# A change to a kernel

A Trainium2 kernel in raw Bass. Each change is traced through the code before it is run; then its result is given, and at the end why.

## The inputs

From the reference program:

~~~python
kernel_name = 'mk_seq_postln_d1_jaxref_r8_3d908b'
~~~

The reference program's inputs, by name, type and shape:

~~~text
L0_attn_x: float32 [4, 1024, 128]
L0_attn_ln_w: float32 [128]
L0_attn_ln_b: float32 [128]
L0_attn_W_in: float32 [128, 512]
L0_attn_conv_w: float32 [256, 1, 4]
L0_attn_conv_b: float32 [256]
L0_attn_W_xproj: float32 [256, 136]
L0_attn_W_dt: float32 [8, 256]
L0_attn_b_dt: float32 [256]
L0_attn_A_log: float32 [256, 64]
L0_attn_D: float32 [256]
L0_attn_W_out: float32 [256, 128]
L0_ffn_router_w: float32 [4, 128, 4]
L0_ffn_router_b: float32 [4, 4]
L0_ffn_ln_g: float32 [4, 4, 128]
L0_ffn_ln_b: float32 [4, 4, 128]
L0_ffn_w1: float32 [4, 4, 128, 512]
L0_ffn_b1: float32 [4, 4, 512]
L0_ffn_w2: float32 [4, 4, 512, 128]
L0_ffn_b2: float32 [4, 4, 128]
~~~

## The kernel

This version passes the check below. Parts that the changes do not touch are left out, as marked.

~~~python
from contextlib import ExitStack
import numpy as np
import concourse.bass as bass
from concourse import mybir
B, L, H = 4, 1024, 128
DI, N, R, KC = 256, 64, 8, 4
NL, E, F = 4, 4, 512
P = 128
HALVES = DI // P
BP = B // 2
TC = 128
NCH = BP * (L // TC)
DB = 128
NBLK = DI // DB
CB = 512 // TC
QD = 2 * CB
NQ = DB // QD
NP = DB // CB
PARTS = 3
RI = 16
ROWS = PARTS * 2 * RI
NRT = NP // RI
CPT = 4
SEG = TC + 1
TS = TC // 64
NT = NCH * TS
TT = 512
NIT = BP * (L // TT)
EPS = 1e-5
IBLK = 544
GT = 4
NG = NT // GT
SLOTS = NCH // BP + 1
def build(nc, x, vecs, chan, a_log, ident, sel, w_in, w_xproj, w_dt, w_out,
# ... lines 35 to 38 left out
    ALU = mybir.AluOpType
    ACT = mybir.ActivationFunctionType
    AX = mybir.AxisListType
    rows_d = nc.dram_tensor("rows_d", (NIT, 2, DI // 64, ROWS, CB, TT), bf16).ap()
    bc_d = nc.dram_tensor("bc_d", (NIT, 2, P, TT), fp32).ap()
    x1_d = nc.dram_tensor("x1_d", (NCH, P, TS, H), fp32).ap()
    u_d = nc.dram_tensor("u_d", (NIT, 2, DI, TT), fp32).ap()
    sz_d = nc.dram_tensor("sz_d", (NIT, 2, DI, TT), fp32).ap()
    ctx = ExitStack()
    with ctx:
        def sb(name, shape, dt=fp32):
            return ctx.enter_context(nc.sbuf_tensor(name, shape, dt))
        def sem(name):
            return ctx.enter_context(nc.semaphore(name))
        PS = ctx.enter_context(nc.psum_tensor("PS", [P, 8, 512], fp32))
        ident_s = sb("ident_s", [P, P])
        selb = sb("selb", [ROWS, RI * P], bf16)
        vecs_s = sb("vecs_s", [P, 2])
        chan_s = sb("chan_s", [P, HALVES, KC + 3])
        A_s = sb("A_s", [P, DI])
# ... lines 59 to 67 left out
        euler = sb("euler", [P, 1])
        ARENA = 36200
        arena = sb("arena", [P, ARENA])
        BEHIND = 11100
        with nc.sbuf_tensor("behind", [P, BEHIND], fp32) as behind:
# ... lines 73 to 76 left out
        def shaped(v, shape):
            if len(shape) == 2:
                v = v.rearrange("p (a b) -> p a b", b=shape[1])
            elif len(shape) == 3:
                v = v.rearrange("p (a b c) -> p a b c", b=shape[1], c=shape[2])
            elif len(shape) == 4:
                v = v.rearrange("p (a b c d) -> p a b c d", b=shape[1], c=shape[2], d=shape[3])
            return v
        def carve(n):
            at_[0] += n
            assert at_[0] <= limit[0], at_[0]
            return space[0][:, at_[0] - n:at_[0]]
        def take(*shape):
            return shaped(carve(int(np.prod(shape))), shape)
        def take_bf16(*shape):
            return shaped(carve(int(np.prod(shape)) // 2).bitcast(bf16), shape)
        at_[0] = 0
        xt = take(2, 4, H)
# ... lines 95 to 121 left out
        G = take(HALVES, TS * P)
# ... lines 123 to 127 left out
        rs_m = take(TS)
        at_[0] = 0
        space[0], limit[0] = behind, BEHIND
        dA = take(2, QD * SEG)
# ... lines 132 to 134 left out
        sel_t = behind[:, at_[0]:at_[0] + RI * P]
        cd = take(TS * 4, IBLK)
# ... lines 137 to 139 left out
        w1g = take(2, E, F)
        w1p = parts_w1[:].rearrange("p (l w e f) -> p l w e f", l=2, w=2, e=E)
# ... lines 142 to 144 left out
        X = take(NT, H)
# ... lines 146 to 151 left out
        lgt = take(GT, E)
        mx = take(GT)
        ex = take(GT, E)
# ... lines 155 to 174 left out
        p_var = sem("p_var")
        p_rs = sem("p_rs")
# ... lines 177 to 180 left out
        weights = sem("weights")
        a_start = sem("a_start")
        zeroed = sem("zeroed")
        prepared = sem("prepared")
        a_x = [sem(f"a_x{i}") for i in range(2)]
# ... lines 186 to 192 left out
        a_pad = sem("a_pad")
# ... lines 194 to 222 left out
        scan_done = sem("scan_done")
        slot_ready = sem("slot_ready")
        carried = sem("carried")
        y_done = sem("y_done")
# ... lines 227 to 238 left out
        f_g = sem("f_g")
# ... lines 240 to 245 left out
        f_lg = sem("f_lg")
        f_link = sem("f_link")
        f_rt = sem("f_rt")
# ... lines 249 to 256 left out
        f_upper = sem("f_upper")
        f_wp = sem("f_wp")
# ... lines 259 to 270 left out
        CARRY0, Y0, EV0, POST0, FIN0, DU0, X0, LG0, XH0 = NBLK, 2, 2, 1, 1, 1, 16, 1, 1
        A_STORES = 2 * (2 + 1)
        ROW_STORES = 2 * PARTS * 2
        F_LOADS = 16 * (E + 2)
        FS0, FY0 = NG * E, 2 * NG * E
        P_LINKS = 3
        HIDDEN = (0, 1, 6)
        LEAD = 0
        P_SUM, SUM_PARTS, P_EVACUATE = 4, 24, 30
        P_TURN, Q_GATE, P_PROJECT, Q_STATS, P_STORE = 1, 2, 11, 6, 22
        block = ctx.enter_context(nc.Block())
        def run_layers(eng, begin, step):
            def layer(at_layer, following):
                step(at_layer, 0, 0, None, True)
                with eng.Fori(0, NG // 2 - 1) as g2:
                    for gp in range(2):
                        step(at_layer, g2 * 2 + gp + 1, 1 - gp, None, True)
                step(at_layer, NG - 1, 1, following, following is not None)
            begin((0, 0, 0))
            layer((0, 0, 0), (1, 0, 1))
            with eng.Fori(1, NL // 2) as l2:
                layer((l2 * 2 - 1, l2 - 1, 1), (l2 * 2, l2, 0))
                layer((l2 * 2, l2, 0), (l2 * 2 + 1, l2, 1))
            layer((NL - 1, NL // 2 - 1, 1), None)
        def apart(eng):
            eng.sem_inc(passed, 1)
        def tokens(v, m, s):
            pair, c = m // (NCH // BP), m % (NCH // BP)
            return v[bass.ds(pair * 2, 2), bass.ds(c * TC + s * 64, 64), :].rearrange("b t h -> t b h")
        def load_bc(eng, m):
            for b in range(2):
                eng.dma_start(bc[N * b:N * b + N, bass.ds(m % 2 * 2 * TC, 2 * TC)].rearrange("n (i t) -> n i t", t=TC),
                              bc_d[m // CPT, b, :, bass.ds(m % CPT * TC, TC)].rearrange("(i n) t -> n i t", n=N)
                              ).then_inc(bc_in, 16)
        def load_rows(eng, m, kk):
            for v in range(2):
                for g in range(NRT):
                    eng.dma_start(rows[0:ROWS, kk, v * NRT + g, :].rearrange("r (j t) -> r j t", t=TC),
                                  rows_d[m // CPT, v, kk * NRT + g, :, :, bass.ds(m % CPT * TC, TC)]
                                  ).then_inc(rows_in[kk], 16)
        def seg(v):
            return v.rearrange("p (c s) -> p c s", s=SEG)
        def run_blocks(eng, emit, tail):
            emit(0, 0, 0, 0)
            for kk in range(1, NBLK):
                emit(0, kk, 1, 0)
            with eng.Fori(1, NCH) as m:
                for kk in range(NBLK):
                    emit(m, kk, 1, int(kk == 1))
            tail(NCH - 1)
        @block.sync
        def _(sp):
            for dst, src in ((ident_s[:], ident), (sel_t[0:ROWS, :], sel), (vecs_s[:], vecs),
                             (chan_s[:], chan), (A_s[:], a_log),
                             (win_s, w_in), (wx_s, w_xproj.rearrange("(h p) n -> p h n", p=P)),
                             (wdt_s[0:R, :], w_dt), (wout_s[:], w_out.rearrange("(h p) n -> p h n", p=P)),
                             (rw_s[:], router_w), (rb_s[:], router_b), (g_s[:], ln_g), (lb_s[:], ln_b),
                             (b1_s[:], b1)):
                sp.dma_start(dst, src).then_inc(weights, 16)
            def load_x(pair, half, bb):
                sp.dma_start(xt[:, bb], x[bass.ds(pair * 2 + bb, 1), half * TT:(half + 1) * TT, :]
                             .rearrange("b (s p) h -> p (b s) h", p=P)).then_inc(a_x[bb], 16)
            for bb in range(2):
                load_x(0, 0, bb)
            with sp.Fori(0, BP) as bp:
                for half in range(2):
                    it = bp * 2 + half
                    m0 = bp * 8 + half * CPT
                    for bb in range(2):
                        sp.wait_ge(a_xn, 2 * it + bb + 1)
                        load_x((bp + half) % BP, 1 - half, bb)
                    for bb in range(2):
                        sp.wait_ge(a_sz, 2 * it + bb + 1)
                        sp.wait_ge(a_u, 2 * it + bb + 1)
                        apart(sp)
                        for dram, s in ((u_d, u_s), (sz_d, sz_s)):
                            sp.dma_start(dram[it, bb].rearrange("(h p) t -> p h t", p=P), s[:, bb]
                                         ).then_inc(a_stored, 16)
                    for bb in range(2):
                        sp.wait_ge(a_bc, 2 * it + bb + 1)
                        apart(sp)
                        sp.dma_start(bc_d[it, bb], bc_t[:, bb]).then_inc(a_stored, 16)
# ... lines 353 to 363 left out
            for bb in range(2):
                sp.wait_ge(a_x[bb], 16 * NIT + 16)
            sp.wait_ge(a_stored, NIT * 16 * A_STORES + 16)
            sp.sem_inc(a_end, 1)
            sp.wait_ge(a_end, 4)
            sp.wait_ge(a_rows, NIT * 16 * ROW_STORES + 16)
            def emit(m, kk, before, post):
                blk = m * NBLK + kk
                if before:
                    sp.wait_ge(du_ready, (blk - 1) * NP + DU0)
# ... lines 374 to 379 left out
                if kk == 1:
                    sp.wait_ge(post_done, m + POST0)
                    apart(sp)
                    for i, dram in enumerate((u_d, sz_d)):
                        for h in range(HALVES):
                            sp.dma_start(usz[:, i, h, :, :], dram[m // CPT, :, h * P:(h + 1) * P,
                                                                  bass.ds(m % CPT * TC, TC)]
                                         .rearrange("b p t -> p b t")).then_inc(post_in, 16)
                    for s in range(TS):
                        sp.dma_start(xres[:, s, :], tokens(x, m, s)).then_inc(post_in, 16)
            run_blocks(sp, emit, lambda m: None)
            sp.wait_ge(y_done, NCH * NBLK - 1 + Y0)
            sp.wait_ge(carried, NCH * NBLK - 1 + CARRY0)
            sp.wait_ge(x1_out, 16 * (NCH - 1) + X0)
            chunks = lambda v, lo, hi: v.rearrange("p (m s) h -> p m (s h)", s=TS)[:, lo:hi]
            stored = lambda lo, hi: x1_d[lo:hi].rearrange("m p s h -> p m (s h)")
            sp.dma_start(chunks(X, 0, NCH - 1), stored(0, NCH - 1)).then_inc(x_in, 16)
            with sp.Fori(0, NL // 2) as l2:
                for lp in range(2):
# ... lines 399 to 405 left out
                    sp.dma_start(b2_s[:, lp], b2[l]).then_inc(f_w[lp], 16)
            sp.wait_ge(x1_out, 16 * NCH + X0)
            sp.dma_start(chunks(X1, 0, NCH), stored(0, NCH)).then_inc(x_in, 16)
            with sp.Fori(0, NG // 2) as g2:
                for gp in range(2):
                    g = g2 * 2 + gp
                    sp.wait_ge(f_fin, g + 1 + FIN0)
                    apart(sp)
                    for s in range(GT):
                        sp.dma_start(tokens(out, g * (GT // TS) + s // TS, s % TS), xo[:, gp, s, :]
                                     ).then_inc(f_out[gp], 16)
            sp.wait_ge(f_out[0], 8 * NT + 64)
            sp.wait_ge(f_out[1], 8 * NT + 64)
        @block.gpsimd
        def _(pool):
            nc.gpsimd.memset(xi[:, :, :, 0:KC - 1], 0.0).then_inc(a_pad, 1)
            nc.gpsimd.memset(carry[:], 0.0).then_inc(zeroed, 1)
            nc.gpsimd.memset(neg_half[:], -0.5).then_inc(zeroed, 1)
            nc.gpsimd.memset(euler[:], float(np.e)).then_inc(zeroed, 1)
            pool.wait_ge(zeroed, 3)
            def rsqrt(rs, asked, answered, count):
                pool.wait_ge(asked, count)
                nc.gpsimd.tensor_tensor(rs, rs, neg_half[:, 0:rs.shape[-1]], ALU.pow).then_inc(answered, 1)
                pool.wait_ge(answered, count)
                apart(pool)
            nc.gpsimd.memset(dA, 0.0).then_inc(prepared, 1)
            pool.wait_ge(prepared, 3)
            nc.gpsimd.memset(cd, 0.0).then_inc(zeroed, 1)
            pool.wait_ge(zeroed, 4)
            pool.sem_inc(a_stored, 16)
            pool.sem_inc(a_rows, 16)
            pool.sem_inc(a_p3, 2)
            pool.sem_inc(a_rl, 2)
            pool.sem_inc(a_tp, 2)
            pool.sem_inc(carried, CARRY0)
            pool.sem_inc(y_done, Y0)
            pool.sem_inc(evacuated, EV0)
            pool.sem_inc(post_done, POST0)
            pool.sem_inc(du_ready, DU0)
            pool.sem_inc(x1_out, X0)
            pool.sem_inc(post_t, 1)
            pool.sem_inc(f_lg, LG0)
            pool.sem_inc(f_xhT, XH0)
            pool.sem_inc(f_y, FY0)
            pool.sem_inc(f_gelu, 3)
            pool.sem_inc(f_fin, FIN0)
            pool.sem_inc(f_out[0], 64)
            pool.sem_inc(f_out[1], 64)
            for bb in range(2):
                rsqrt(rs_a[:, bb], a_var, a_rs, bb + 1)
            with pool.Fori(0, BP) as bp:
                for half in range(2):
                    it = bp * 2 + half
                    for bb in range(2):
                        rsqrt(rs_a[:, bb], a_var, a_rs, 2 * it + bb + 3)
                    for bb in range(2):
                        pool.wait_ge(a_p2, 2 * it + bb + 1)
                        nc.gpsimd.tensor_tensor(part[bb][2], rest[:, bb], part[bb][1], ALU.subtract).then_inc(a_p3, 1)
            pool.wait_ge(a_p3, 2 * NIT + 2)
            pool.wait_ge(a_end, 4)
            def emit(m, kk, before, post):
                blk = m * NBLK + kk
                if kk == 1:
                    pool.wait_ge(y_done, blk - 1 + Y0)
                    pool.wait_ge(bc_in, 32 * (m + 1))
                    pool.wait_ge(carried, blk + CARRY0)
                    for b in range(2):
                        dst = cd[64 * b:64 * b + 64].rearrange("p g (i s) -> p g i s", s=34)[:, :, :, b]
                        src = bc[64 * b:64 * b + 64, bass.ds(m % 2 * 2 * TC + TC, TC)].rearrange(
                            "p (g i) -> p g i", i=16)
                        nc.gpsimd.tensor_copy(dst, src).then_inc(c_spread, 1)
                    pool.wait_ge(c_spread, 2 * m + 2)
                pool.wait_ge(carried, blk - NBLK + 1 + CARRY0)
                slot = m % (NCH // BP)
                for q in range(NQ):
                    if before or q > 1:
                        pool.wait_ge(scan_done, blk * NQ + q - 1)
                    nc.gpsimd.tensor_copy(seg(dB[:, q % 2])[:, :, 0],
                                          carry[:, slot, kk * DB + q * QD:kk * DB + (q + 1) * QD]
                                          ).then_inc(slot_ready, 1)
                    if post and q == Q_STATS + 2:
                        rsqrt(rs_m, p_var, p_rs, m)
                pool.wait_ge(scan_done, blk * NQ + NQ)
                nc.gpsimd.tensor_copy(carry[:, slot + 1, kk * DB:(kk + 1) * DB],
                                      seg(hb[:, kk])[:, :, TC]).then_inc(carried, 1)
            run_blocks(pool, emit, lambda m: rsqrt(rs_m, p_var, p_rs, m + 1))
            def stage_exp(n):
                pool.wait_ge(f_lg, n + 1 + LG0)
                nc.gpsimd.tensor_tensor(ex, euler[:].unsqueeze(2).broadcast_to([P, GT, E]), lgt, ALU.pow
                                        ).then_inc(f_rt, 1)
            def prepare(l, pair, lp):
                pool.wait_ge(f_w[lp], F_LOADS * (pair + 1))
                pool.wait_ge(f_y, NG * E * (l + 1))
                for e in range(E):
                    nc.gpsimd.tensor_tensor(w1g[:, lp, e], w1_s[:, lp, e],
                                            g_s[:, bass.ds(l * E + e, 1)].broadcast_to([P, F]), ALU.mult
                                            ).then_inc(f_g, 1)
            def begin(first_layer):
                prepare(*first_layer)
                rsqrt(rs_f, f_var, f_rs, 1)
                stage_exp(0)
            def step(layer, g, gp, new, more):
                n = layer[0] * NG + g
                if more:
                    rsqrt(rs_f, f_var, f_rs, n + 2)
                if new:
                    prepare(*new)
                if more:
                    stage_exp(n + 1)
                if isinstance(layer[0], int) and layer[0] == NL - 1 and not (isinstance(g, int) and g == 0):
                    rsqrt(rs_o, o_var, o_rs, g)
            run_layers(pool, begin, step)
            rsqrt(rs_o, o_var, o_rs, NG)
        @block.scalar
        def _(act):
            act.wait_ge(weights, 16 * 14)
            nc.scalar.activation(A_s[:], A_s[:], ACT.Exp).then_inc(a_start, 1)
            with act.Fori(0, BP) as bp:
                for half in range(2):
                    it = bp * 2 + half
                    for bb in range(2):
                        act.wait_ge(a_tp, 2 * it + bb + 3)
# ... lines 528 to 569 left out
            act.sem_inc(a_end, 1)
            act.wait_ge(prepared, 3)
            def evacuate(m, kk):
                act.wait_ge(y_done, m * NBLK + kk + 1 + Y0)
                if kk == 0:
                    act.wait_ge(post_t, m + 1)
                nc.scalar.activation(ysb[:, :, kk * DB:(kk + 1) * DB],
                                     PS[:, 4 + kk, 0:TS * DB].rearrange("p (s d) -> p s d", d=DB),
                                     ACT.Identity).then_inc(evacuated, 1)
            def store_x1(m):
                act.wait_ge(post_done, m + 1 + POST0)
                act.dma_start(x1_d[m], x1c).then_inc(x1_out, 16)
            def emit(m, kk, before, post):
                blk = m * NBLK + kk
                for p in range(NP):
                    q = p // 2
                    if p % 2 == 0 and (before or q > 1):
                        act.wait_ge(scan_done, blk * NQ + q - 1)
                    act.wait_ge(arg_ready, blk * NP + p + 1)
                    for j in range(CB):
# ... lines 590 to 597 left out
                    if post and p == P_STORE:
                        store_x1(m - 1)
            def tail(m):
                evacuate(m, NBLK - 1)
                store_x1(m)
            run_blocks(act, emit, tail)
            def step(layer, g, gp, new, more):
                l, pair, lp = layer
                n = l * NG + g
                if isinstance(g, int) and g == 0:
                    act.wait_ge(f_bias, l + 1)
                for e in range(E):
                    act.wait_ge(f_y, FY0 + E * n + e - 1)
                    for c in range(GT):
                        act.wait_ge(f_h, E * GT * n + GT * e + c + 1)
                        nc.scalar.activation(hT[:, e % 2, c], PS[:, HIDDEN[(GT * e + c) % 3], :], ACT.Gelu,
                                             bias=bias1[:, lp, e * GT + c:e * GT + c + 1]
                                             ).then_inc(f_gelu, 1)
            run_layers(act, lambda first_layer: None, step)
        @block.tensor
        def _(pe):
            pe.wait_ge(weights, 16 * 14)
            with pe.Fori(0, BP) as bp:
                for half in range(2):
# ... lines 622 to 658 left out
            def sum_states(m, kk, part):
                if part == 0:
                    blk = m * NBLK + kk
                    pe.wait_ge(scan_done, (blk + 1) * NQ)
                    pe.wait_ge(evacuated, blk - 1 + EV0)
                    if kk == 0:
# ... lines 665 to 671 left out
                if part == SUM_PARTS - 1:
                    last.then_inc(y_done, 1)
            def turn(m):
                pe.wait_ge(evacuated, (m + 1) * NBLK + EV0)
                for h in range(HALVES):
                    for s in range(TS):
                        last = nc.tensor.transpose(PS[:, 6, (h * TS + s) * P:(h * TS + s + 1) * P],
                                                   ysb[:, s, h * P:(h + 1) * P], ident_s[:])
                last.then_inc(post_t, 1)
            def project(m):
                pe.wait_ge(g_done, m + 1)
                for s in range(TS):
                    for h in range(HALVES):
                        last = nc.tensor.matmul(PS[:, 7, s * P:(s + 1) * P], G[:, h, s * P:(s + 1) * P],
                                                wout_s[:, h], start=(h == 0), stop=(h == 1))
                last.then_inc(out_ready, 1)
            def spread_delta(blk, kk, p, reused):
                if reused:
                    pe.wait_ge(exp_done, blk * NP + p - 1)
                i, g = p % RI, p // RI
                nc.tensor.matmul(PS[:, p % 2, :], selb[:, i * P:(i + 1) * P], rows[0:ROWS, kk, g, :],
                                 start=True, stop=True).then_inc(arg_ready, 1)
            def spread_du(blk, kk, p, reused):
                if reused:
                    pe.wait_ge(mult_done, blk * NP + p - 1)
                i, g = p % RI, p // RI
                nc.tensor.matmul(PS[:, 2 + p % 2, :], selb[:, i * P:(i + 1) * P], rows[0:ROWS, kk, NRT + g, :],
                                 start=True, stop=True).then_inc(du_ready, 1)
            def emit(m, kk, before, post):
                blk = m * NBLK + kk
                pe.wait_ge(rows_in[kk], 64 * m + 64)
                for p in range(NP):
# ... lines 704 to 712 left out
                    if before and 0 <= p - P_SUM < SUM_PARTS:
                        sum_states(m if kk else m - 1, 1 - kk, p - P_SUM)
            def tail(m):
                for p in range(NP - LEAD, NP):
                    spread_du(m * NBLK + NBLK - 1, NBLK - 1, p, 1)
                for part in range(SUM_PARTS):
                    sum_states(m, NBLK - 1, part)
                turn(m)
                project(m)
            run_blocks(pe, emit, tail)
            def stage_xt(n):
                pe.wait_ge(f_xg, n + 1)
                pe.wait_ge(f_lg, n + LG0)
                for s in range(GT):
                    last = nc.tensor.transpose(PS[:, 4, s * P:(s + 1) * P], xg[:, s], ident_s[:])
                last.then_inc(f_xT, 1)
            def stage_xh(n):
                pe.wait_ge(f_xn, n + 1)
                for s in range(GT):
                    last = nc.tensor.transpose(PS[:, 5, s * P:(s + 1) * P], xhs[:, s], ident_s[:])
                last.then_inc(f_xhT, 1)
            def stage_route(n, l, gp):
                pe.wait_ge(f_xTs, n + 1)
                for s in range(GT):
                    last = nc.tensor.matmul(PS[:, 4, s * E:(s + 1) * E], xTs[:, gp, s * P:(s + 1) * P],
                                            rw_s[:, bass.ds(l * E, E)], start=True, stop=True)
                last.then_inc(f_lm, 1)
            def stage_ct(n, gp):
                pe.wait_ge(f_cw, n + 1)
                for s in range(GT):
                    last = nc.tensor.transpose(PS[0:E, 5, s * P:(s + 1) * P], comb[:, gp, s * E:(s + 1) * E],
                                               ident_s[:])
                last.then_inc(f_ct, 1)
            def stage_b2(n, lp, gp):
                pe.wait_ge(f_cts, n + 1)
                for s in range(GT):
                    last = nc.tensor.matmul(PS[:, 7, s * P:(s + 1) * P], combT[0:E, gp, s * P:(s + 1) * P],
                                            b2_s[0:E, lp], start=True, stop=True)
                last.then_inc(f_yb, 1)
            def bias_of_offset(l, pair, lp):
                pe.wait_ge(f_w[lp], F_LOADS * (pair + 1))
                for ec in range(E * GT):
                    e, c = ec // GT, ec % GT
                    last = nc.tensor.matmul(PS[:, 4, ec:ec + 1], w1_s[:, lp, e, c * P:(c + 1) * P],
                                            lb_s[:, bass.ds(l * E + e, 1)], start=True, stop=True)
                last.then_inc(f_bp, 1)
                pe.wait_ge(f_bias, l + 1)
            def first(n, lp, gp, e):
                for c in range(GT):
                    i = E * GT * n + GT * e + c
                    pe.wait_ge(f_gelu, i + (3 if e == c == 0 else 1))
                    for part_w, part_x in ((0, 0), (0, 1), (1, 0)):
                        last = nc.tensor.matmul(PS[:, HIDDEN[(GT * e + c) % 3], :],
                                                w1p[:, lp, part_w, e, c * P:(c + 1) * P],
                                                xhT[:, gp, part_x],
                                                start=(part_w + part_x == 0), stop=(part_w == 1))
                    last.then_inc(f_h, 1)
            def second(n, lp, e):
                pe.wait_ge(f_gelu, E * GT * n + GT * e + GT + 3)
                pe.wait_ge(f_sum, FS0 + E * n + e - 1)
                for s in range(GT):
                    for c in range(GT):
                        last = nc.tensor.matmul(PS[:, 2 + e % 2, s * P:(s + 1) * P], hT[:, e % 2, c, s * P:(s + 1) * P],
                                                w2_s[:, lp, e * GT + c], start=(c == 0), stop=(c == GT - 1))
                last.then_inc(f_y, 1)
            def begin(first_layer):
                pe.wait_ge(f_lg, LG0)
                bias_of_offset(*first_layer)
                stage_xt(0)
                stage_xh(0)
                stage_route(0, 0, 0)
                stage_ct(0, 0)
                stage_b2(0, 0, 0)
                pe.wait_ge(f_xhTs, 1)
            def step(layer, g, gp, new, more):
                l, pair, lp = layer
                n = l * NG + g
                next_l, _, next_lp = new or layer
                if isinstance(g, int) and g == 0:
                    pe.wait_ge(f_wp, l * E + E)
                pe.wait_ge(f_xhTs, n + 1)
                first(n, lp, gp, 0)
                if new:
                    pe.wait_ge(f_lg, n + 1 + LG0)
                    bias_of_offset(*new)
                if more:
                    stage_xt(n + 1)
                first(n, lp, gp, 1)
                if more:
                    stage_xh(n + 1)
                second(n, lp, 0)
                if more:
                    stage_route(n + 1, next_l, 1 - gp)
                first(n, lp, gp, 2)
                second(n, lp, 1)
                first(n, lp, gp, 3)
                second(n, lp, 2)
                if more:
                    stage_ct(n + 1, 1 - gp)
                second(n, lp, 3)
                if more:
                    stage_b2(n + 1, next_lp, 1 - gp)
            run_layers(pe, begin, step)
        @block.vector
        def _(dve):
            def moments(link, links, src, st, mv, rs, tiles, asked):
                for s in range(tiles):
                    last = nc.vector.bn_stats(st[:, s, :], src(s))
                last.then_inc(link, 1)
                dve.wait_ge(link, links + 1)
                apart(dve)
                for s in range(tiles):
                    last = nc.vector.bn_aggr(mv[:, s, :], st[:, s, :])
                last.then_inc(link, 1)
                dve.wait_ge(link, links + 2)
                nc.vector.tensor_scalar(rs, mv[:, :, 1], EPS, None, ALU.add).then_inc(asked, 1)
            def scaled(src, mv, rs, dst, tiles):
                for s in range(tiles):
                    last = nc.vector.tensor_scalar(dst(s), src(s), mv[:, s, 0:1], rs[:, s:s + 1],
                                                   ALU.subtract, ALU.mult)
                return last
            def normalise(link, links, src, st, mv, rs, dst, tiles, asked, answered, count):
                moments(link, links, src, st, mv, rs, tiles, asked)
                dve.wait_ge(answered, count)
                return scaled(src, mv, rs, dst, tiles)
            dve.wait_ge(weights, 16 * 14)
            dve.wait_ge(a_start, 1)
            nc.vector.tensor_scalar(A_s[:], A_s[:], -1.0, None, ALU.mult).then_inc(prepared, 1)
            nc.vector.tensor_copy(selb[:], sel_t[0:ROWS, :]).then_inc(prepared, 1)
            dve.wait_ge(a_pad, 1)
            def normalise_x(it):
                for bb in range(2):
                    dve.wait_ge(a_x[bb], 16 * it + 16)
                    moments(a_link, (2 * it + bb) * 2, lambda s: xt[:, bb, s], st_a[:, bb], mv_a[:, bb],
                            rs_a[:, bb], 4, a_var)
                dve.wait_ge(a_tp, 2 * it + 2)
                for bb in range(2):
                    dve.wait_ge(a_rs, 2 * it + bb + 1)
                    scaled(lambda s: xt[:, bb, s], mv_a[:, bb], rs_a[:, bb], lambda s: xn[:, bb, s], 4
                           ).then_inc(a_xn, 1)
            normalise_x(0)
            with dve.Fori(0, BP) as bp:
                for half in range(2):
                    it = bp * 2 + half
                    for bb in range(2):
                        dve.wait_ge(a_xi, 2 * it + bb + 1)
                        for t in range(KC):
                            for h in range(HALVES):
                                tap = chan_s[:, h, t:t + 1]
                                if t == 0:
                                    last = nc.vector.tensor_scalar(conv[:, bb, h], xi[:, bb, h, t:t + TT], tap, None,
                                                                   ALU.mult)
                                else:
                                    last = nc.vector.scalar_tensor_tensor(conv[:, bb, h], xi[:, bb, h, t:t + TT], tap,
                                                                          conv[:, bb, h], ALU.mult, ALU.add)
                            if t < KC - 1:
                                last.then_inc(a_tap, 1)
                                dve.wait_ge(a_tap, (2 * it + bb) * (KC - 1) + t + 1)
                            else:
                                last.then_inc(a_conv, 1)
                        dve.wait_ge(a_conv, 2 * (2 * it + bb) + 1)
                        pad = xi[:, bb, :, 0:KC - 1]
                        if half == 0:
                            nc.vector.tensor_copy(pad, xi[:, bb, :, TT:]).then_inc(a_conv, 1)
                        else:
                            nc.vector.memset(pad, 0.0).then_inc(a_conv, 1)
# ... lines 879 to 888 left out
                    for bb in range(2):
                        dve.wait_ge(a_mag, 4 * it + 3 + bb)
                        nc.vector.tensor_scalar(one_p[:, bb], mag[:, bb], 1.0, None, ALU.add).then_inc(a_onep, 1)
                    for bb in range(2):
                        dve.wait_ge(a_onep, 2 * it + bb + 1)
                        nc.vector.scalar_tensor_tensor(slip[:, bb], one_p[:, bb], 1.0, mag[:, bb], ALU.subtract,
                                                       ALU.subtract).then_inc(a_slip, 1)
                    for bb in range(2):
                        dve.wait_ge(a_ln, 2 * it + bb + 1)
                        dve.wait_ge(a_slip, 2 * it + bb + 1)
                        nc.vector.tensor_tensor(lg[:, bb], lg[:, bb], slip[:, bb], ALU.subtract).then_inc(a_exact, 1)
                    for bb in range(2):
                        dve.wait_ge(a_exact, 2 * it + bb + 1)
                        dve.wait_ge(a_rl, 2 * it + bb + 3)
                        nc.vector.tensor_tensor(dd[:, bb, 0], lg[:, bb], rl[:, bb], ALU.add).then_inc(a_delta, 1)
                    for bb in range(2):
                        dve.wait_ge(a_delta, 2 * it + bb + 1)
                        nc.vector.tensor_tensor(dd[:, bb, 1], dd[:, bb, 0], u_s[:, bb], ALU.mult).then_inc(a_du, 1)
                    for bb in range(2):
                        dve.wait_ge(a_p1, 2 * it + bb + 1)
                        nc.vector.tensor_tensor(rest[:, bb], dd[:, bb], part[bb][0], ALU.subtract).then_inc(a_rest, 1)
            dve.wait_ge(a_du, 2 * NIT)
            dve.sem_inc(a_end, 1)
# ... lines 912 to 914 left out
            def gate(m):
                dve.wait_ge(post_in, 96 * m + 96)
                dve.wait_ge(post_t, m + 2)
                tok = lambda v: v.rearrange("p b (s t) -> p s t b", s=TS)
                flat = lambda v: v.rearrange("p (s t b) -> p s t b", s=TS, b=2)
                for h in range(HALVES):
                    last = nc.vector.scalar_tensor_tensor(flat(G[:, h]), tok(usz[:, 0, h]),
                                                          chan_s[:, h, KC + 2:KC + 3],
                                                          flat(PS[:, 6, h * TS * P:(h + 1) * TS * P]),
                                                          ALU.mult, ALU.add)
                last.then_inc(g_link, 1)
                dve.wait_ge(g_link, m + 1)
                for h in range(HALVES):
                    last = nc.vector.tensor_tensor(flat(G[:, h]), flat(G[:, h]), tok(usz[:, 1, h]), ALU.mult)
                last.then_inc(g_done, 1)
            def chunk_stats(m):
                dve.wait_ge(out_ready, m + 1)
                nc.vector.scalar_tensor_tensor(xsum, xres, 2.0,
                                               PS[:, 7, 0:TS * H].rearrange("p (s h) -> p s h", h=H),
                                               ALU.mult, ALU.add).then_inc(p_link, 1)
                dve.wait_ge(p_link, m * P_LINKS + 1)
                moments(p_link, m * P_LINKS + 1, lambda s: xsum[:, s], st_m, mv_m, rs_m, TS, p_var)
            def chunk_norm(m):
                dve.wait_ge(x1_out, 16 * m + X0)
                dve.wait_ge(p_rs, m + 1)
                scaled(lambda s: xsum[:, s], mv_m, rs_m, lambda s: x1c[:, s], TS).then_inc(post_done, 1)
            def emit(m, kk, before, post):
                blk = m * NBLK + kk
                dve.wait_ge(bc_in, 32 * (m + 1))
                Bc = bc[:, bass.ds(m % 2 * 2 * TC, TC)].unsqueeze(1).broadcast_to([P, CB, TC])
                def times_b(q, r):
                    if before or q > 1:
                        dve.wait_ge(scan_done, blk * NQ + q - 1)
                    dve.wait_ge(du_ready, blk * NP + 2 * q + r + 1 + DU0)
                    nc.vector.tensor_tensor(seg(dB[:, q % 2])[:, r * CB:(r + 1) * CB, 1:],
                                            PS[:, 2 + r, :].rearrange("p (c t) -> p c t", c=CB), Bc,
                                            ALU.mult).then_inc(mult_done, 1)
                times_b(0, 0)
                for q in range(NQ):
                    times_b(q, 1)
                    if q < NQ - 1:
                        times_b(q + 1, 0)
                    dve.wait_ge(mult_done, blk * NP + 2 * q + 2)
                    dve.wait_ge(exp_done, blk * NP + 2 * q + 2)
                    dve.wait_ge(slot_ready, blk * NQ + q + 1)
                    if q == 0 and kk == 1 and isinstance(m, int):
                        dve.wait_ge(a_rows, NIT * 16 * ROW_STORES + 16)
                    if q == 0:
                        dve.wait_ge(y_done, blk - 1 + Y0)
                        dve.wait_ge(carried, blk - 1 + CARRY0)
                    nc.vector.tensor_tensor_scan(hb[:, kk, q * QD * SEG:(q + 1) * QD * SEG], dA[:, q % 2],
                                                 dB[:, q % 2], 0.0, ALU.mult, ALU.add).then_inc(scan_done, 1)
                    if post and q == Q_GATE:
                        gate(m - 1)
                    if post and q == Q_STATS:
                        chunk_stats(m - 1)
                    if post and q == Q_STATS + 1:
                        chunk_norm(m - 1)
            def tail(m):
                gate(m)
                chunk_stats(m)
                chunk_norm(m)
            run_blocks(dve, emit, tail)
            dve.wait_ge(carried, NCH * NBLK + CARRY0)
            dve.wait_ge(post_done, NCH + POST0)
            dve.wait_ge(f_w[0], F_LOADS)
            nc.vector.memset(order, 0.0).then_inc(f_sum, FS0)
            dve.wait_ge(f_sum, FS0)
            dve.wait_ge(x_in, 16)
            nc.vector.tensor_copy(X[:, NT - TS:], x1c).then_inc(f_last, 1)
            dve.wait_ge(f_last, 1)
            F_LINKS = 12
            def at(v, g, s):
                return v[:, bass.ds(g * GT + s, 1), :].rearrange("p a h -> p (a h)")
            def stage_norm(n, g):
                dve.wait_ge(f_sum, E * n + E)
                dve.wait_ge(f_xhT, n + XH0)
                nc.vector.tensor_copy(xg, X[:, bass.ds(g * GT, GT), :]).then_inc(f_xg, 1)
                normalise(f_link, n * F_LINKS, lambda s: at(X, g, s), st_f, mv_f, rs_f, lambda s: xhs[:, s], GT,
                          f_var, f_rs, n + 1).then_inc(f_xn, 1)
            def stage_xt(n, gp):
                dve.wait_ge(f_xT, n + 1)
                nc.vector.tensor_copy(xTs[:, gp], PS[:, 4, :]).then_inc(f_xTs, 1)
            def each(v):
                return v.unsqueeze(2).broadcast_to([P, GT, E])
            def stage_scores(n, l):
                dve.wait_ge(f_lm, n + 1)
                nc.vector.tensor_tensor(lgt, PS[:, 4, 0:GT * E].rearrange("p (s e) -> p s e", e=E),
                                        rb_s[:, bass.ds(l * E, E)].unsqueeze(1).broadcast_to([P, GT, E]),
                                        ALU.add).then_inc(f_link, 1)
                dve.wait_ge(f_link, n * F_LINKS + 3)
                nc.vector.reduce_max(mx, lgt, AX.X).then_inc(f_link, 1)
                dve.wait_ge(f_link, n * F_LINKS + 4)
                nc.vector.tensor_tensor(lgt, lgt, each(mx), ALU.subtract).then_inc(f_lg, 1)
            def stage_router(n, gp):
                dve.wait_ge(f_rt, n + 1)
                nc.vector.reduce_sum(sm, ex, AX.X).then_inc(f_link, 1)
                dve.wait_ge(f_link, n * F_LINKS + 5)
                nc.vector.reciprocal(sm, sm).then_inc(f_link, 1)
                dve.wait_ge(f_link, n * F_LINKS + 6)
                nc.vector.tensor_tensor(pr, ex, each(sm), ALU.mult).then_inc(f_link, 1)
                dve.wait_ge(f_link, n * F_LINKS + 7)
                for j in range(E):
                    pj = pr[:, :, j:j + 1]
                    if j > 0:
                        last = nc.vector.tensor_tensor(order[:, :, j, 0:j], pj.broadcast_to([P, GT, j]),
                                                       pr[:, :, 0:j], ALU.is_gt)
                    if j < E - 1:
                        last = nc.vector.tensor_tensor(order[:, :, j, j + 1:], pj.broadcast_to([P, GT, E - 1 - j]),
                                                       pr[:, :, j + 1:], ALU.is_ge)
                last.then_inc(f_link, 1)
                dve.wait_ge(f_link, n * F_LINKS + 8)
                nc.vector.reduce_sum(rank, order.rearrange("p s j e -> p s e j"), AX.X).then_inc(f_link, 1)
                dve.wait_ge(f_link, n * F_LINKS + 9)
                nc.vector.scalar_tensor_tensor(selp, rank, 2.0, pr, ALU.is_lt, ALU.mult).then_inc(f_link, 1)
                dve.wait_ge(f_link, n * F_LINKS + 10)
                nc.vector.reduce_sum(sm, selp, AX.X).then_inc(f_link, 1)
                dve.wait_ge(f_link, n * F_LINKS + 11)
                nc.vector.reciprocal(sm, sm).then_inc(f_link, 1)
                dve.wait_ge(f_link, n * F_LINKS + 12)
                cw = comb[:, gp].rearrange("p (s e) -> p s e", e=E)
                nc.vector.tensor_tensor(cw, selp, each(sm), ALU.mult).then_inc(f_cw, 1)
                dve.wait_ge(f_cw, n + 1)
                nc.vector.reduce_sum(csum[:, gp], cw, AX.X).then_inc(f_cs, 1)
            def stage_cts(n, gp):
                dve.wait_ge(f_ct, n + 1)
                nc.vector.tensor_copy(combT[0:E, gp], PS[0:E, 5, :]).then_inc(f_cts, 1)
            def start_sum(n, g, gp):
                dve.wait_ge(f_yb, n + 1)
                dve.wait_ge(f_cs, n + 1)
                for s in range(GT):
                    last = nc.vector.scalar_tensor_tensor(at(X, g, s), at(X, g, s), csum[:, gp, s:s + 1],
                                                          PS[:, 7, s * P:(s + 1) * P], ALU.mult, ALU.add)
                last.then_inc(f_x0, 1)
            def add_expert(n, g, gp, e):
                dve.wait_ge(f_y, FY0 + E * n + e + 1)
                dve.wait_ge(f_x0, n + 1)
                dve.wait_ge(f_sum, FS0 + E * n + e)
                for s in range(GT):
                    last = nc.vector.scalar_tensor_tensor(at(X, g, s), PS[:, 2 + e % 2, s * P:(s + 1) * P],
                                                          comb[:, gp, s * E + e:s * E + e + 1], at(X, g, s),
                                                          ALU.mult, ALU.add)
                last.then_inc(f_sum, 1)
            def split_xh(n, gp):
                dve.wait_ge(f_xhT, n + 1 + XH0)
                nc.vector.tensor_copy(xhT[:, gp, 0], PS[:, 5, :]).then_inc(f_xhu, 1)
                dve.wait_ge(f_xhu, n + 1)
                nc.vector.tensor_tensor(xhT[:, gp, 1], PS[:, 5, :], xhT[:, gp, 0].bitcast(fp32), ALU.subtract).then_inc(f_xhTs, 1)
            def split_w1(l, lp):
                for e in range(E):
                    dve.wait_ge(f_g, E * l + e + 1)
                    nc.vector.tensor_copy(w1p[:, lp, 0, e], w1g[:, lp, e]).then_inc(f_upper, 1)
                for e in range(E):
                    dve.wait_ge(f_upper, E * l + e + 1)
                    nc.vector.tensor_tensor(w1p[:, lp, 1, e], w1g[:, lp, e], w1p[:, lp, 0, e].bitcast(fp32), ALU.subtract
                                            ).then_inc(f_wp, 1)
            def add_bias(l, lp):
                dve.wait_ge(f_bp, l + 1)
                nc.vector.tensor_tensor(bias1[:, lp], PS[:, 4, 0:E * GT], b1_s[:, bass.ds(l * E * GT, E * GT)],
                                        ALU.add).then_inc(f_bias, 1)
            O_LINKS = 3
            def finish(g, gp):
                dve.wait_ge(x_in, 32)
                dve.wait_ge(f_sum, FS0 + E * (NG * (NL - 1) + g + 1))
                dve.wait_ge(f_fin, g + FIN0)
                tiles = lambda v: v[:, bass.ds(g * GT, GT), :]
                nc.vector.tensor_tensor(xsum_o, tiles(X), tiles(X1), ALU.add).then_inc(f_fl, 1)
                dve.wait_ge(f_fl, g * O_LINKS + 1)
                dve.wait_ge(f_out[gp], 64 * (g // 2) + 64)
                normalise(f_fl, g * O_LINKS + 1, lambda s: xsum_o[:, s], st_o, mv_o, rs_o, lambda s: xo[:, gp, s],
                          GT, o_var, o_rs, g + 1).then_inc(f_fin, 1)
            def last_layer(l):
                return isinstance(l, int) and l == NL - 1
            def begin(first_layer):
                add_bias(0, 0)
                stage_norm(0, 0)
                stage_xt(0, 0)
                split_xh(0, 0)
                stage_scores(0, 0)
                stage_router(0, 0)
                stage_cts(0, 0)
                split_w1(0, 0)
            def step(layer, g, gp, new, more):
                l, pair, lp = layer
                n = l * NG + g
                next_l, _, next_lp = new or layer
                if new:
                    add_bias(next_l, next_lp)
                if more:
                    stage_norm(n + 1, 0 if new else g + 1)
                start_sum(n, g, gp)
                if more:
                    stage_xt(n + 1, 1 - gp)
                add_expert(n, g, gp, 0)
                if more:
                    split_xh(n + 1, 1 - gp)
                    stage_scores(n + 1, next_l)
                add_expert(n, g, gp, 1)
                if more:
                    stage_router(n + 1, 1 - gp)
                add_expert(n, g, gp, 2)
                if more:
                    stage_cts(n + 1, 1 - gp)
                if new:
                    split_w1(next_l, next_lp)
                if last_layer(l) and not (isinstance(g, int) and g == 0):
                    finish(g - 1, 1 - gp)
                add_expert(n, g, gp, 3)
            run_layers(dve, begin, step)
            finish(NG - 1, 1)
_INS = ["x", "vecs", "chan", "a_log", "ident", "sel", "w_in", "w_xproj", "w_dt", "w_out",
        "router_w", "router_b", "ln_g", "ln_b", "w1", "b1", "w2", "b2"]
def kernel(L0_attn_x, L0_attn_ln_w, L0_attn_ln_b, L0_attn_W_in, L0_attn_conv_w, L0_attn_conv_b, L0_attn_W_xproj,
# ... lines 1128 to 1130 left out
    from concourse.bass_utils import run_bass_kernel_spmd
    f = lambda v: np.asarray(v)
    halves = lambda v: f(v).reshape(HALVES, P).T[:, :, None]
    sel = np.zeros((PARTS, 2, RI, RI, 2, N), np.float32)
    for b in range(2):
# ... lines 1136 to 1157 left out
    for name in _INS:
        a = np.ascontiguousarray(data[name])
        arrays[f"in_{name}"] = a
        args.append(nc.dram_tensor(f"in_{name}", a.shape, mybir.dt.from_np(a.dtype), kind="ExternalInput").ap())
    out = nc.dram_tensor("out_dram", (B, L, H), mybir.dt.float32, kind="ExternalOutput").ap()
# ... lines 1163 to 1166 left out
~~~

## The check

Each version is built for the chip and then run in the instruction-level simulator with its race detector on. The run must end, and the outputs must be finite and agree with the reference within bounds. A version can fail by a data race, a semaphore race, a deadlock, NaN or inf, wrong values, a read of memory that it has not written, or a refusal by the build. The simulator fills memory that was never written with NaN and refuses most reads of bytes that still belong to an earlier tile.

## Change 1, to the kernel above

~~~diff
--- before.py
+++ after.py
@@ -320,6 +320,11 @@
             tail(NCH - 1)
         @block.sync
         def _(sp):
+            def load_x(pair, half, bb):
+                sp.dma_start(xt[:, bb], x[bass.ds(pair * 2 + bb, 1), half * TT:(half + 1) * TT, :]
+                             .rearrange("b (s p) h -> p (b s) h", p=P)).then_inc(a_x[bb], 16)
+            for bb in range(2):
+                load_x(0, 0, bb)
             for dst, src in ((ident_s[:], ident), (sel_t[0:ROWS, :], sel), (vecs_s[:], vecs),
                              (chan_s[:], chan), (A_s[:], a_log),
                              (win_s, w_in), (wx_s, w_xproj.rearrange("(h p) n -> p h n", p=P)),
@@ -327,11 +332,6 @@
                              (rw_s[:], router_w), (rb_s[:], router_b), (g_s[:], ln_g), (lb_s[:], ln_b),
                              (b1_s[:], b1)):
                 sp.dma_start(dst, src).then_inc(weights, 16)
-            def load_x(pair, half, bb):
-                sp.dma_start(xt[:, bb], x[bass.ds(pair * 2 + bb, 1), half * TT:(half + 1) * TT, :]
-                             .rearrange("b (s p) h -> p (b s) h", p=P)).then_inc(a_x[bb], 16)
-            for bb in range(2):
-                load_x(0, 0, bb)
             with sp.Fori(0, BP) as bp:
                 for half in range(2):
                     it = bp * 2 + half
@@ -428,10 +428,6 @@
                 nc.gpsimd.tensor_tensor(rs, rs, neg_half[:, 0:rs.shape[-1]], ALU.pow).then_inc(answered, 1)
                 pool.wait_ge(answered, count)
                 apart(pool)
-            nc.gpsimd.memset(dA, 0.0).then_inc(prepared, 1)
-            pool.wait_ge(prepared, 3)
-            nc.gpsimd.memset(cd, 0.0).then_inc(zeroed, 1)
-            pool.wait_ge(zeroed, 4)
             pool.sem_inc(a_stored, 16)
             pool.sem_inc(a_rows, 16)
             pool.sem_inc(a_p3, 2)
@@ -453,6 +449,10 @@
             pool.sem_inc(f_out[1], 64)
             for bb in range(2):
                 rsqrt(rs_a[:, bb], a_var, a_rs, bb + 1)
+            nc.gpsimd.memset(dA, 0.0).then_inc(prepared, 1)
+            pool.wait_ge(prepared, 3)
+            nc.gpsimd.memset(cd, 0.0).then_inc(zeroed, 1)
+            pool.wait_ge(zeroed, 4)
             with pool.Fori(0, BP) as bp:
                 for half in range(2):
                     it = bp * 2 + half
@@ -488,11 +488,6 @@
                 pool.wait_ge(scan_done, blk * NQ + NQ)
                 nc.gpsimd.tensor_copy(carry[:, slot + 1, kk * DB:(kk + 1) * DB],
                                       seg(hb[:, kk])[:, :, TC]).then_inc(carried, 1)
-            run_blocks(pool, emit, lambda m: rsqrt(rs_m, p_var, p_rs, m + 1))
-            def stage_exp(n):
-                pool.wait_ge(f_lg, n + 1 + LG0)
-                nc.gpsimd.tensor_tensor(ex, euler[:].unsqueeze(2).broadcast_to([P, GT, E]), lgt, ALU.pow
-                                        ).then_inc(f_rt, 1)
             def prepare(l, pair, lp):
                 pool.wait_ge(f_w[lp], F_LOADS * (pair + 1))
                 pool.wait_ge(f_y, NG * E * (l + 1))
@@ -500,8 +495,16 @@
                     nc.gpsimd.tensor_tensor(w1g[:, lp, e], w1_s[:, lp, e],
                                             g_s[:, bass.ds(l * E + e, 1)].broadcast_to([P, F]), ALU.mult
                                             ).then_inc(f_g, 1)
+            def tail(m):
+                pool.wait_ge(y_done, NCH * NBLK - 1 + Y0)
+                prepare(0, 0, 0)
+                rsqrt(rs_m, p_var, p_rs, m + 1)
+            run_blocks(pool, emit, tail)
+            def stage_exp(n):
+                pool.wait_ge(f_lg, n + 1 + LG0)
+                nc.gpsimd.tensor_tensor(ex, euler[:].unsqueeze(2).broadcast_to([P, GT, E]), lgt, ALU.pow
+                                        ).then_inc(f_rt, 1)
             def begin(first_layer):
-                prepare(*first_layer)
                 rsqrt(rs_f, f_var, f_rs, 1)
                 stage_exp(0)
             def step(layer, g, gp, new, more):
@@ -835,11 +838,6 @@
                 moments(link, links, src, st, mv, rs, tiles, asked)
                 dve.wait_ge(answered, count)
                 return scaled(src, mv, rs, dst, tiles)
-            dve.wait_ge(weights, 16 * 14)
-            dve.wait_ge(a_start, 1)
-            nc.vector.tensor_scalar(A_s[:], A_s[:], -1.0, None, ALU.mult).then_inc(prepared, 1)
-            nc.vector.tensor_copy(selb[:], sel_t[0:ROWS, :]).then_inc(prepared, 1)
-            dve.wait_ge(a_pad, 1)
             def normalise_x(it):
                 for bb in range(2):
                     dve.wait_ge(a_x[bb], 16 * it + 16)
@@ -851,6 +849,11 @@
                     scaled(lambda s: xt[:, bb, s], mv_a[:, bb], rs_a[:, bb], lambda s: xn[:, bb, s], 4
                            ).then_inc(a_xn, 1)
             normalise_x(0)
+            dve.wait_ge(weights, 16 * 14)
+            dve.wait_ge(a_start, 1)
+            nc.vector.tensor_scalar(A_s[:], A_s[:], -1.0, None, ALU.mult).then_inc(prepared, 1)
+            nc.vector.tensor_copy(selb[:], sel_t[0:ROWS, :]).then_inc(prepared, 1)
+            dve.wait_ge(a_pad, 1)
             with dve.Fori(0, BP) as bp:
                 for half in range(2):
                     it = bp * 2 + half
@@ -970,7 +973,17 @@
                         chunk_stats(m - 1)
                     if post and q == Q_STATS + 1:
                         chunk_norm(m - 1)
+            def split_w1(l, lp):
+                for e in range(E):
+                    dve.wait_ge(f_g, E * l + e + 1)
+                    nc.vector.tensor_copy(w1p[:, lp, 0, e], w1g[:, lp, e]).then_inc(f_upper, 1)
+                for e in range(E):
+                    dve.wait_ge(f_upper, E * l + e + 1)
+                    nc.vector.tensor_tensor(w1p[:, lp, 1, e], w1g[:, lp, e], w1p[:, lp, 0, e].bitcast(fp32), ALU.subtract
+                                            ).then_inc(f_wp, 1)
             def tail(m):
+                dve.wait_ge(scan_done, NCH * NBLK * NQ)
+                split_w1(0, 0)
                 gate(m)
                 chunk_stats(m)
                 chunk_norm(m)
@@ -1060,14 +1073,6 @@
                 nc.vector.tensor_copy(xhT[:, gp, 0], PS[:, 5, :]).then_inc(f_xhu, 1)
                 dve.wait_ge(f_xhu, n + 1)
                 nc.vector.tensor_tensor(xhT[:, gp, 1], PS[:, 5, :], xhT[:, gp, 0].bitcast(fp32), ALU.subtract).then_inc(f_xhTs, 1)
-            def split_w1(l, lp):
-                for e in range(E):
-                    dve.wait_ge(f_g, E * l + e + 1)
-                    nc.vector.tensor_copy(w1p[:, lp, 0, e], w1g[:, lp, e]).then_inc(f_upper, 1)
-                for e in range(E):
-                    dve.wait_ge(f_upper, E * l + e + 1)
-                    nc.vector.tensor_tensor(w1p[:, lp, 1, e], w1g[:, lp, e], w1p[:, lp, 0, e].bitcast(fp32), ALU.subtract
-                                            ).then_inc(f_wp, 1)
             def add_bias(l, lp):
                 dve.wait_ge(f_bp, l + 1)
                 nc.vector.tensor_tensor(bias1[:, lp], PS[:, 4, 0:E * GT], b1_s[:, bass.ds(l * E * GT, E * GT)],
@@ -1093,7 +1098,6 @@
                 stage_scores(0, 0)
                 stage_router(0, 0)
                 stage_cts(0, 0)
-                split_w1(0, 0)
             def step(layer, g, gp, new, more):
                 l, pair, lp = layer
                 n = l * NG + g
~~~

### Trace

1. Hunks in order.
- SP: `load_x(0, 0, bb)` moves ahead of the 14 weight loads (`xt`, `a_x`, `weights`).
- Pool: the memsets of `dA` and `cd`, with the waits `prepared >= 3` and `zeroed >= 4`, move behind the `sem_inc` list and the first two `rsqrt` calls.
- Pool: `prepare(0, 0, 0)` leaves `begin` for a new `tail`, behind `y_done >= NCH*NBLK-1+Y0` and before the last `rsqrt(rs_m)` (`w1g`, `w1_s`, `g_s`, `f_w[0]`, `f_y`, `f_g`).
- DVE: the `weights`, `a_start` and `a_pad` waits, the `A_s` negation and the `selb` copy move behind `normalise_x(0)`.
- DVE: `split_w1(0, 0)` leaves `begin` for `tail`, behind `scan_done >= NCH*NBLK*NQ` and before `gate` (`w1p`, `f_upper`, `f_wp`).

2. Constants: NCH = 16, NBLK = 2, NQ = 16, NG = 8, E = 4, FY0 = 64, F_LOADS = 96. No buffer, shape or operand type is new.

3. SP order. The x loads count on `a_x[bb]` and the weight loads on `weights`. Every reader waits for the full count, 16 or 224, so issue order decides nothing.

4. Can the prologue deadlock? `normalise_x(0)` waits for `a_x >= 16`, posts `a_var`, then waits for `a_tp >= 2` and `a_rs >= bb+1`. Pool reaches `sem_inc(a_tp, 2)` after only `zeroed >= 3`, then answers both `rsqrt` calls. DVE proceeds, posts `prepared` twice, Pool's `dA` memset adds the third, and `pool.wait_ge(prepared, 3)` passes. `normalise_x` reads `xt`, `st_a`, `mv_a`, `rs_a` and no weights.

5. Moved memsets. `cd` is taken at the offset where `sel_t` starts, and its memset still follows `prepared >= 3`, which includes the `selb` copy. The seeds `carried` and `y_done` now precede the memsets. ACT still waits for `prepared >= 3` before writing `dA`. Pool's copy into `cd` still comes after `zeroed >= 4`, and DVE's scan waits for `slot_ready`, posted later on Pool. PE's reads of `selb` sit behind `rows_in`, hence from block 1 on behind `a_end >= 4`, which DVE posts after later waits.

6. Does `f_y >= NG*E*(0+1) = 32` hold in Pool's tail? `pool.sem_inc(f_y, FY0)` set it to 64 in the prologue, and PE adds nothing before the expert phase. The wait passes at once.

7. Can `f_w[0] >= 96` arrive before the tail ends? After its blocks SP waits for `y_done >= 33`, `carried >= 33` and `x1_out >= 16*15+16 = 256`. `y_done` = 33 means blocks 0 to 30 are summed; block 30 is summed in PE's `emit(15, 1)`. `x1_out` = 256 needs `store_x1(14)`, issued in ACT's `emit(15, 1)`. Neither depends on a tail. The weight loads follow; their loop body (lines 399 to 405) is left out.

8. Tail chain. Pool `prepare` raises `f_g` to 4. DVE `split_w1` waits for `f_g >= 1..4` and `f_upper >= 1..4`, then runs `gate(15)` and `chunk_stats(15)`, which posts `p_var` = 16. Pool is by then at `rsqrt(rs_m, ..., 16)`. `prepare` needs no DVE tail work, so the printed lines form no cycle. The counts seen by `prepare(1, ...)` and by PE's `f_wp >= 4` are unchanged.

9. Does writing `w1g[:, 0]` collide with scan-phase data? `w1g` is taken after `cd`, beyond lines 137 to 139, which are left out. `2*E*F` = 4096 floats. With `dA` at 2064 and `cd` at 8*544 = 4352 floats, a restart of `at_` there is plausible but unprinted. If it restarts in `behind` right before `w1g`, `w1g[:, 0]` covers floats 0 to 2047, inside `dA`. The last scan reads `dA`, and Pool's `wait_ge(scan_done, blk*NQ+NQ)` = 512 in `emit(15, 1)` precedes the tail. ACT's writes of `dA` precede those scans through `exp_done`.

10. Pool's neighbours. The last carry copy reads `hb[:, 1]` and writes `carry`. The new tail does not wait for `carried >= 34` before `prepare`. PE's tail `sum_states(15, 1)` is not covered by `y_done >= 33` either. A race with these two would need `w1g[:, 0]` to alias `hb[:, 1]`, `carry` or `cd`; the printed lines show no such overlap. `sum_states` is partly left out.

11. Does writing `w1p[:, 0]` early collide? It is a view of `parts_w1`, whose allocation is left out. In `begin` the split followed the waits `carried >= 34` and `post_done >= 17`. It now follows `scan_done >= 512` and, through `f_g`, `y_done >= 33` and SP's waits. Still live are, among others, `hb[:, 1]`, `cd`, `ysb`, `G`, `usz`, `xres`, `xsum` and `x1c`. The printed lines show `w1p` overlapping none of them. DVE's own last scan is closed by the new `scan_done` wait, which matters because the Trainium skill, "VectorE: DVE Perf Modes", warns that same-engine order does not make a read-after-write safe.

12. Reads. `g_s` was loaded under `weights`, and Pool is behind that through `prepared >= 3`. `w1_s[:, 0]` is covered by `f_w[0] >= 96`.

13. Weighing. No certain fault follows from the printed lines. The riskiest new accesses are the early writes of `w1g[:, 0]` and `w1p[:, 0]`, closed against the scan data by `dve.wait_ge(scan_done, NCH * NBLK * NQ)` and `pool.wait_ge(y_done, NCH * NBLK - 1 + Y0)`. A race through unprinted aliasing remains the main doubt. The forecast is a pass.

Verdict before the run: it passes the check (chance of passing: 66 in 100).

### Result

The version passed the check.

## Why change 1 passed

A near version deadlocked:

~~~text
DeadlockException: Deadlock detected!
simulate(): machine quiescent with 7 timeline(s) still parked — deadlock:
  The program has branches, so an instruction said to be still to come may never run.
  Core 0: PE is stuck at I-3598 (RegisterAlu, just before kernel.py:630): a_rl (Sem145) is 0 and must be >= 2. PL I-708 (EventSemaphore) would add 2, but comes 4 instructions after I-703, where PL is stuck; 4 more instructions would add to it.
[cut]
~~~

From that version to this one:

~~~diff
--- before.py
+++ after.py
@@ -429,8 +429,4 @@
                 pool.wait_ge(answered, count)
                 apart(pool)
-            nc.gpsimd.memset(dA, 0.0).then_inc(prepared, 1)
-            pool.wait_ge(prepared, 3)
-            nc.gpsimd.memset(cd, 0.0).then_inc(zeroed, 1)
-            pool.wait_ge(zeroed, 4)
             pool.sem_inc(a_stored, 16)
             pool.sem_inc(a_rows, 16)
@@ -454,4 +450,8 @@
             for bb in range(2):
                 rsqrt(rs_a[:, bb], a_var, a_rs, bb + 1)
+            nc.gpsimd.memset(dA, 0.0).then_inc(prepared, 1)
+            pool.wait_ge(prepared, 3)
+            nc.gpsimd.memset(cd, 0.0).then_inc(zeroed, 1)
+            pool.wait_ge(zeroed, 4)
             with pool.Fori(0, BP) as bp:
                 for half in range(2):
~~~

The tightest place is the prologue handshake between DVE and Pool. The change puts `normalise_x(0)` ahead of DVE's two `then_inc(prepared, 1)` instructions. That call waits for `a_tp >= 2` and `a_rs >= 1, 2`, and both depend on Pool. `prepared` reaches 3 only from Pool's `dA` memset plus those two DVE increments.

The rule comes from the code: Pool may wait for `prepared >= 3` only after giving DVE what `normalise_x(0)` needs. This version places `pool.wait_ge(prepared, 3)` behind `pool.sem_inc(a_tp, 2)` and the two `rsqrt(rs_a[:, bb], a_var, a_rs, bb + 1)` calls.

The near version left that wait ahead of the seeds. Pool stops with `prepared` at 1, and DVE stops at `dve.wait_ge(a_tp, 2 * it + 2)`. The message shows a bystander: PE at I-3598 finds `a_rl` at 0. I-708, Pool's `pool.sem_inc(a_rl, 2)`, lies 4 instructions behind I-703, where Pool is stuck. Of Pool's waits ahead of the seeds, only `prepared >= 3` depends on another engine, so Pool is stuck there; the cut message does not name the cycle. The original kernel had the same Pool order, but there DVE posted `prepared` before `normalise_x(0)`.

The `cd` memset over `sel_t` still follows `prepared >= 3`, hence the `selb` copy. A chip run is not run.

The trace in hindsight. Step 11 gives a false reason for DVE's new `scan_done` wait: `split_w1` reads `w1g` and `w1p`, not the scan's output, so this is no read-after-write, and `f_g >= 1` already follows Pool's wait for `scan_done >= 512`. Step 4 decided it: Pool reaches `sem_inc(a_tp, 2)` and both `rsqrt` calls after only `zeroed >= 3`. Step 13 ranked the early `w1g` and `w1p` writes as riskiest, while the near run broke at the prologue order.

Steps 5 (ACT's `dA` writes, the caller of `load_rows`), 7 (the weight-load loop) and 9 to 11 (placement of `w1g` and `parts_w1`, `sum_states`) rested on left-out lines; the restart of `at_` in step 9 was a guess. The pass settles the aliasing doubt and the tail chain through `f_w[0] >= 96` for the simulator only.

To carry over. When a raw Bass change moves an engine's increments behind a block that itself waits, list who must post each of that block's semaphores, seeds included. Check that the posting engine does not first wait for the increments just delayed.
